# A change to a kernel

A Trainium2 kernel in raw Bass. Each change is traced through the code before it is run; then its result is given, and at the end why.

## The inputs

From the reference program:

~~~python
kernel_name = 'mk_rec_standalone_d1_rec_r8_9c35a6'
_drawn_inputs = setup_inputs
def setup_inputs(seed: int=0):
    np.random.seed(seed)
    _w = jnp.asarray
    def _rec_inputs():
        import jax
        import jax.numpy as jnp
        _rk = jax.random.key(seed)
        r_goods = -6.35064e-05 + 0.99983 * jax.random.normal(jax.random.fold_in(_rk, 1), (2048, 200, 32), jnp.float32)
        r_candidate_ad = -0.00499425 + 1.0058 * jax.random.normal(jax.random.fold_in(_rk, 2), (2048, 32), jnp.float32)
        return (r_goods, r_candidate_ad)
    r_goods, r_candidate_ad = _rec_inputs()
    def _L0_rec_setup():
        import jax, jax.numpy as jnp
        import numpy as np
        B, N, K = (1024, 200, 32)
        HID = 36
        IN_DIM = K * (K + 2)
        key = jax.random.key(seed)
        ks = jax.random.split(key, 4)
        candidate_ad = jax.random.normal(ks[0], (B, K), dtype=jnp.float32)
        goods = jax.random.normal(ks[1], (B, N, K), dtype=jnp.float32)
        W1 = jax.random.normal(ks[2], (IN_DIM, HID), dtype=jnp.float32) * (1.0 / np.sqrt(IN_DIM))
        b1 = jnp.zeros((HID,), dtype=jnp.float32)
        W2 = jax.random.normal(ks[3], (HID, 1), dtype=jnp.float32) * (1.0 / np.sqrt(HID))
        b2 = jnp.zeros((1,), dtype=jnp.float32)
        return {'candidate_ad': candidate_ad, 'goods': goods, 'W1': W1, 'b1': b1, 'W2': W2, 'b2': b2}
    _L0_rec_all = _L0_rec_setup()
    _L0_rec_in = {k: v for k, v in _L0_rec_all.items() if k in ('W1', 'b1', 'W2', 'b2')}
    del _L0_rec_all
    return {'r_goods': r_goods, 'r_candidate_ad': r_candidate_ad, 'L0_rec_W1': _L0_rec_in['W1'], 'L0_rec_b1': _L0_rec_in['b1'], 'L0_rec_W2': _L0_rec_in['W2'], 'L0_rec_b2': _L0_rec_in['b2']}
def setup_inputs(seed=0):
    import zlib
    import numpy as np
    out = dict(_drawn_inputs(seed))
    spreads = {'L0_rec_b1': (0.0, 0.352)}
    factors = {}
    for name, (base, spread) in spreads.items():
        noise = np.random.default_rng([zlib.crc32(name.encode()), seed]).standard_normal(out[name].shape)
        drawn = base * np.exp(spread * noise) if base else spread * noise
        out[name] = jnp.asarray(drawn.astype(out[name].dtype))
    for name, factor in factors.items():
        out[name] = (out[name] * factor).astype(out[name].dtype)
    return out
~~~

## The kernel

This version passes the check below. Lines that stand in the diff are not repeated here, as marked.

~~~python
from contextlib import ExitStack
import concourse.bass as bass
from concourse import mybir
F32 = mybir.dt.float32
BF16 = mybir.dt.bfloat16
ALU = mybir.AluOpType
ACT = mybir.ActivationFunctionType
# ... lines 8 to 40 stand in the diff
            return ctx.enter_context(nc.sbuf_tensor(name, shape, dt))
        def ps(name, shape):
# ... lines 43 to 326 stand in the diff
    from concourse.bass_utils import run_bass_kernel_spmd
    f32 = np.float32
    w1 = np.asarray(L0_rec_W1)
# ... lines 330 to 379 stand in the diff
~~~

## The check

Each version is built for the chip and then run in the instruction-level simulator with its race detector on. The run must end, and the outputs must be finite and agree with the reference within bounds. A version can fail by a data race, a semaphore race, a deadlock, NaN or inf, wrong values, a read of memory that it has not written, or a refusal by the build. The simulator fills memory that was never written with NaN and refuses most reads of bytes that still belong to an earlier tile. The race detector takes semaphore waits and drains, with what follows from them, as order. Queue order serves between TensorE's matmuls and transposes, except in the row-tile case below; on another engine it does not order a compute instruction's write after an earlier compute instruction's read, whatever the distance. It also counts as data races, when nothing orders them, two engines on one PSUM bank and 32-partition quadrant, reads included; two matmuls from different row tiles of one tiling mode into one bank and quadrant; and two Pool instructions in which different Q7 cores both read or both write the same 16 partitions, the cores being counted from each operand's start partition. A wait on an engine's compute instruction covers its earlier compute instructions. Most reads of SBUF or PSUM bytes last written under another tensor's name are refused, padding included.

## Change 1, to the kernel above

~~~diff
--- before.py
+++ after.py
@@ -8,33 +8,38 @@
 P = 128
 B, N, K, H = 2048, 200, 32, 36
 Q = 4
-S = 4
-HM = 32
-HR = H - HM
-TILE_B = Q * S
-TILES = B // TILE_B
-BLOCK = 8
-PAIRS = BLOCK // 2
-BLOCKS = TILES // BLOCK
-GROUPS = TILES * S
-UNROLL = 2 * BLOCK
-TURNS = TILES // UNROLL
+HALF_H = H // 2
+ROWS = 3 * H + HALF_H
+DUO_B = 7
+U = 4
+DUOS = 294
+UNITS = 2 * DUOS
+TILES = UNITS // U
+BLOCK = 4
+COL_TILES = 4
+DUOS_C = BLOCK * U // 2 // COL_TILES
+SLOTS = 16
+TURNS = TILES // SLOTS
+REST = TILES - TURNS * SLOTS
+TURN_BLOCKS = SLOTS // BLOCK
+BLOCKS = TURNS * TURN_BLOCKS
+ACT_SLOTS = 8
 BD_SLOTS = 4
-LAG = 12
+SUM_LAG = 2
+LAG = 9
 PARTS = 3
-LOAD_AHEAD = 4
+CUT_AT = BLOCK + 2
+MOVE_AT = 15
+STORE = 8
 W1_CHUNKS = 6
 BANK = 512
 C_QMASK = 0
-C_B1M = C_QMASK + Q
-C_B1R = C_B1M + 1
-C_B2 = C_B1R + 1
+C_B1 = C_QMASK + Q
+C_B2 = C_B1 + 2
 C_W1B = C_B2 + 1
-C_W1AM = C_W1B + H
-C_W1AR = C_W1AM + P
-C_W2M = C_W1AR + 2 * HM
-C_W2R = C_W2M + 2 * S * 32
-C_ALL = C_W2R + 32
+C_W1A = C_W1B + H
+C_W2 = C_W1A + 2 * P
+C_ALL = C_W2 + DUOS_C * 2 * 32
 def build(nc, goods_t, cand_t, w1_outer, small, spread, out_t):
     with ExitStack() as ctx:
         def sb(name, shape, dt=F32):
@@ -43,284 +48,277 @@
             return ctx.enter_context(nc.psum_tensor(name, shape, F32))
         def sem(name):
             return ctx.enter_context(nc.semaphore(name))
-        goods = sb("goods", [P, UNROLL, S, N])
-        act = sb("act", [P, UNROLL, S, N])
-        act_rest = sb("act_rest", [P, UNROLL // 2, N])
-        wb = sb("wb", [P, H, GROUPS])
-        bd_main = sb("bd_main", [P, BD_SLOTS, S, Q, HM])
-        bd_rest = sb("bd_rest", [P, BD_SLOTS, S, 2, Q, HR])
+        goods = sb("goods", [P, SLOTS, U, N])
+        act = sb("act", [P, ACT_SLOTS, U, N])
+        wb = sb("wb", [P, H, DUOS, 2])
+        bd = sb("bd", [P, BD_SLOTS, U, ROWS])
         consts = sb("consts", [P, C_ALL])
-        spread_sb = sb("spread_sb", [PARTS * 32, 2 * S, P], BF16)
-        bias_main = sb("bias_main", [P, GROUPS])
-        bias_rest = sb("bias_rest", [P, TILES // 2])
+        spread_sb = sb("spread_sb", [PARTS * 32, DUOS_C * 2, P], BF16)
+        bias = sb("bias", [P, DUOS, 2])
         wsum = sb("wsum", [P, N])
         left = sb("left", [P, N])
         parts = sb("parts", [P, PARTS, N], BF16)
-        stack = sb("stack", [PARTS * 32, 2, PAIRS, N], BF16)
-        out_stage = sb("out_stage", [P, 2, BLOCK * S])
-        act_flat = act[:, :, :, :].rearrange("p u s n -> p (u s n)")
+        stack = sb("stack", [PARTS * 32, 2, COL_TILES, N], BF16)
+        out_stage = sb("out_stage", [P, SLOTS * U])
+        act_flat = act[:, :, :, :].rearrange("p t u n -> p (t u n)")
         w1_bd = act_flat[:, 0:H * P].rearrange("p (h c) -> p h c", h=H)
-        cand = act_flat[:, H * P:H * P + GROUPS]
+        cand = act_flat[:, H * P:H * P + UNITS].rearrange("p (a d) -> p a d", a=2)
         qmask = consts[:, C_QMASK:C_QMASK + Q]
-        b1_main = consts[:, C_B1M:C_B1M + 1]
-        b1_rest = consts[:, C_B1R:C_B1R + 1]
+        b1 = consts[:, C_B1:C_B1 + 2]
         b2 = consts[:, C_B2:C_B2 + 1]
         w1_goods = consts[:, C_W1B:C_W1B + H]
-        w1a_main = consts[:, C_W1AM:C_W1AM + P]
-        w1a_rest = consts[:, C_W1AR:C_W1AR + 64].rearrange("p (t c) -> p t c", t=2)
-        w2_main = consts[:, C_W2M:C_W2M + 2 * S * 32].rearrange("p (v c) -> p v c", v=2 * S)
-        w2_rest = consts[:, C_W2R:C_W2R + 32]
+        w1_cand = consts[:, C_W1A:C_W1A + 2 * P].rearrange("p (a c) -> p a c", a=2)
+        w2 = consts[:, C_W2:C_ALL].rearrange("p (v c) -> p v c", c=32)
+        bias_flat = bias[:, :, :].rearrange("p d a -> p (d a)")
         z_ps = [[ps(f"z_ps{a}{b}", [P, BANK]) for b in range(2)] for a in range(2)]
-        rest_ps = ps("rest_ps", [P, BANK])
-        w_ps = ps("w_ps", [P, BANK])
+        w_ps = [ps(f"w_ps{a}", [P, BANK]) for a in range(2)]
         spread_ps = [ps(f"spread_ps{a}", [P, BANK]) for a in range(2)]
         wb_ps = [z_ps[0][0], z_ps[0][1], z_ps[1][0], z_ps[1][1]]
         consts_loaded = sem("consts_loaded")
         cand_loaded = sem("cand_loaded")
         spread_loaded = sem("spread_loaded")
         w1_loaded = [sem(f"w1_loaded{i}") for i in range(W1_CHUNKS)]
-        goods_loaded = [sem(f"goods_loaded{i}") for i in range(UNROLL)]
-        stack_loaded = [sem(f"stack_loaded{m}") for m in range(PAIRS)]
-        out_stored = sem("out_stored")
+        goods_loaded = [sem(f"goods_loaded{i}") for i in range(SLOTS)]
+        stack_loaded = [sem(f"stack_loaded{m}") for m in range(COL_TILES)]
+        out_stored = [sem(f"out_stored{i}") for i in range(SLOTS // STORE)]
         wb_made = sem("wb_made")
-        wb_kept_dve = sem("wb_kept_dve")
-        wb_kept_act = sem("wb_kept_act")
+        wb_kept = [sem("wb_kept0"), sem("wb_kept1")]
         bias_made = sem("bias_made")
         bias_kept = sem("bias_kept")
-        bd_zeroed = sem("bd_zeroed")
         bd_ready = sem("bd_ready")
         z_done = sem("z_done")
-        rest_done = sem("rest_done")
         act_done = sem("act_done")
-        act_rest_done = sem("act_rest_done")
-        w_done = sem("w_done")
-        w_read = sem("w_read")
+        w_made = sem("w_made")
+        w_kept = sem("w_kept")
         part_step = sem("part_step")
         spread_done = sem("spread_done")
         pooled = sem("pooled")
         block = ctx.enter_context(nc.Block())
         def turns(eng, step):
-            for u in range(UNROLL):
+            for u in range(SLOTS):
                 step(0, u)
             with eng.Fori(1, TURNS) as turn:
-                for u in range(UNROLL):
+                for u in range(SLOTS):
                     step(turn, u)
         def reached(turn, u, least):
-            return not isinstance(turn, int) or UNROLL * turn + u >= least
-        def stack_dmas(eng, turn, v, pairs):
-            k = 2 * turn + v // BLOCK
-            eng.wait_ge(part_step, 4 * k + 4)
-            for m in pairs:
-                for part in range(PARTS):
-                    eng.dma_start(stack[32 * part:32 * part + 32, (v // BLOCK) % 2, m, :],
-                                  parts[32 * m:32 * m + 32, part, :]).then_inc(stack_loaded[m], 16)
+            return not isinstance(turn, int) or SLOTS * turn + u >= least
         @block.sync
         def _(sp):
-            sp.dma_start(cand, cand_t[:, :]).then_inc(cand_loaded, 16)
+            sp.dma_start(cand, cand_t[:, :, :]).then_inc(cand_loaded, 16)
             step_h = H // W1_CHUNKS
             for c in range(W1_CHUNKS):
                 sp.dma_start(w1_bd[:, c * step_h:(c + 1) * step_h, :],
                              w1_outer[:, c * step_h:(c + 1) * step_h, :]).then_inc(w1_loaded[c], 16)
-            def store(turn, v):
-                k = 2 * turn + v // BLOCK
-                sp.wait_ge(pooled, 2 * BLOCK * k + 2 * BLOCK)
-                sp.dma_start(out_t[:, bass.ds(BLOCK * S * k, BLOCK * S)],
-                             out_stage[:, (v // BLOCK) % 2, :]).then_inc(out_stored, 16)
-            def step(turn, u):
-                if u % BLOCK == 5 and reached(turn, u, 13):
-                    stack_dmas(sp, turn, u - 13, range(0, 2))
-                if u == BLOCK and reached(turn, u, UNROLL):
-                    store(turn, -UNROLL)
-                if u == UNROLL - 1 and reached(turn, u, UNROLL):
-                    store(turn, -BLOCK)
-                if reached(turn, u, UNROLL):
-                    sp.wait_ge(pooled, 2 * (UNROLL * turn + u - UNROLL) + 2)
+            def move(k, half):
+                sp.wait_ge(part_step, 3 * k + 3)
+                for m in range(COL_TILES):
+                    sp.dma_start(stack[:, half, m, :], parts[32 * m:32 * m + 32, :, :]).then_inc(stack_loaded[m], 16)
+            def moves(turn, u):
+                first = u - MOVE_AT
+                if first % BLOCK == 0 and reached(turn, u, MOVE_AT):
+                    move(TURN_BLOCKS * turn + first // BLOCK, (first // BLOCK) % 2)
+            def store(turn, offset, tiles):
+                tile = SLOTS * turn + offset
+                sp.wait_ge(pooled, 2 * (tile + tiles))
+                sp.dma_start(out_t[:, bass.ds(U * tile, U * tiles)],
+                             out_stage[:, U * offset:U * (offset + tiles)]).then_inc(out_stored[offset // STORE], 16)
+            def step(turn, u):
+                moves(turn, u)
+                if u % STORE == STORE - 1 and reached(turn, u, SLOTS):
+                    store(turn - 1, u + 1 - STORE, STORE)
+                if reached(turn, u, SLOTS):
+                    sp.wait_ge(pooled, 2 * (SLOTS * turn + u - SLOTS) + 2)
                 sp.dma_start(goods[:, u, :, :].rearrange("p s n -> p (s n)"),
-                             goods_t[:, bass.ds(UNROLL * turn + u, 1), :].rearrange("p o n -> p (o n)")
+                             goods_t[:, bass.ds(SLOTS * turn + u, 1), :].rearrange("p o n -> p (o n)")
                              ).then_inc(goods_loaded[u], 16)
             turns(sp, step)
-            stack_dmas(sp, TURNS, 5 - 13, range(0, 2))
-            store(TURNS, -16)
-            store(TURNS, -8)
-            sp.wait_ge(out_stored, 16 * BLOCKS)
+            for u in range(REST):
+                step(TURNS, u)
+            for u in range(REST, MOVE_AT + 1):
+                moves(TURNS, u)
+            store(TURNS - 1, 0, STORE)
+            store(TURNS - 1, STORE, STORE)
+            store(TURNS, 0, REST)
+            sp.wait_ge(out_stored[0], 16 * (TURNS + 1))
+            sp.wait_ge(out_stored[1], 16 * TURNS)
         @block.gpsimd
         def _(pool):
-            nc.gpsimd.memset(bd_rest[:, :, :, :, :, :].rearrange("p a s t q h -> p (a s t q h)"), 0.0).then_inc(bd_zeroed, 1)
-            pool.wait_ge(bd_zeroed, 1)
             pool.wait_ge(consts_loaded, 16)
-            pool.wait_ge(wb_kept_dve, H // 2)
-            pool.wait_ge(wb_kept_act, H // 2)
+            pool.wait_ge(wb_kept[0], H)
+            pool.wait_ge(wb_kept[1], H)
             def step(turn, u):
                 slot = u % BD_SLOTS
+                tile = SLOTS * turn + u
                 if reached(turn, u, BD_SLOTS):
-                    pool.wait_ge(rest_done, UNROLL * turn + u - BD_SLOTS + 1)
-                for lo, n, dst in ((0, HM, bd_main[:, slot, :, :, :]),
-                                   (HM, HR, bd_rest[:, slot, :, u % 2, :, :])):
-                    src = wb[:, lo:lo + n, bass.ds(S * (UNROLL * turn + u), S)].rearrange("p h s -> p s h")
+                    pool.wait_ge(z_done, 2 * (tile - BD_SLOTS) + 2)
+                src = wb[:, :, bass.ds(U // 2 * tile, U // 2), :].rearrange("p h d a -> p (d a) h")
+                nc.gpsimd.tensor_tensor(
+                    bd[:, slot, :, 0:3 * H].rearrange("p u (q h) -> p u q h", q=3),
+                    src.unsqueeze(2).broadcast_to([P, U, 3, H]),
+                    qmask[:, 0:3].unsqueeze(1).unsqueeze(3).broadcast_to([P, U, 3, H]), ALU.mult).then_inc(bd_ready, 1)
+                for a in range(2):
+                    src = wb[:, HALF_H * a:HALF_H * (a + 1), bass.ds(U // 2 * tile, U // 2), a]
                     nc.gpsimd.tensor_tensor(
-                        dst, src.unsqueeze(2).broadcast_to([P, S, Q, n]),
-                        qmask.unsqueeze(1).unsqueeze(3).broadcast_to([P, S, Q, n]), ALU.mult).then_inc(bd_ready, 1)
+                        bd[:, slot, a::2, 3 * H:ROWS], src.rearrange("p h d -> p d h"),
+                        qmask[:, 3:4].unsqueeze(1).broadcast_to([P, U // 2, HALF_H]), ALU.mult).then_inc(bd_ready, 1)
             turns(pool, step)
+            for u in range(REST):
+                step(TURNS, u)
         @block.tensor
         def _(pe):
             pe.wait_ge(cand_loaded, 16)
             for h in range(H):
                 if h % (H // W1_CHUNKS) == 0:
                     pe.wait_ge(w1_loaded[h // (H // W1_CHUNKS)], 16)
-                if h >= 4:
-                    pe.wait_ge(wb_kept_act if h % 2 else wb_kept_dve, h // 2 - 1)
-                nc.tensor.matmul(wb_ps[h % 4][:, :], w1_bd[:, h, :], cand,
-                                 start=True, stop=True).then_inc(wb_made, 1)
+                for a in range(2):
+                    if h >= 2:
+                        pe.wait_ge(wb_kept[a], h - 1)
+                    nc.tensor.matmul(wb_ps[2 * (h % 2) + a][:, 0:DUOS], w1_bd[:, h, :], cand[:, a, :],
+                                     start=True, stop=True).then_inc(wb_made, 1)
             pe.wait_ge(consts_loaded, 16)
-            nc.tensor.matmul(w_ps[:, :], w1a_main, cand, start=True, stop=True)
-            cand_v = cand.rearrange("p (m t s) -> p m t s", t=2, s=S)
-            for s in range(S):
-                for t in range(2):
-                    last = nc.tensor.matmul(rest_ps[32 * s:32 * s + 32, 0:TILES // 2], w1a_rest[:, t, :],
-                                            cand_v[:, :, t, s], start=(t == 0), stop=(t == 1))
-            last.then_inc(bias_made, 1)
+            for a in range(2):
+                nc.tensor.matmul(spread_ps[a][:, 0:DUOS], w1_cand[:, a, :], cand[:, a, :],
+                                 start=True, stop=True).then_inc(bias_made, 1)
             pe.wait_ge(spread_loaded, 16)
             pe.wait_ge(bias_kept, 2)
-            def row_sums(turn, u):
-                v = u - BLOCK
-                k = 2 * turn + v // BLOCK
-                s0 = UNROLL * turn + u
-                pe.wait_ge(act_done, 2 * s0)
-                pe.wait_ge(act_rest_done, BLOCK // 2 * (k + 1))
-                if not isinstance(k, int) or k >= 1:
-                    pe.wait_ge(w_read, k)
-                for t in range(2):
-                    for s in range(S):
-                        for m in range(PAIRS):
-                            nc.tensor.matmul(w_ps[32 * m:32 * m + 32, 0:N], w2_main[:, S * t + s, :],
-                                             act[:, (v + 2 * m + t) % UNROLL, s, :],
-                                             start=(t == 0 and s == 0), stop=False)
-                for m in range(PAIRS):
-                    last = nc.tensor.matmul(w_ps[32 * m:32 * m + 32, 0:N], w2_rest,
-                                            act_rest[:, ((v + 2 * m) % UNROLL) // 2, :], start=False, stop=True)
-                last.then_inc(w_done, 1)
-            def spread_step(turn, v):
-                t8 = v % BLOCK
-                k = 2 * turn + v // BLOCK
-                tile = UNROLL * turn + v
-                if t8 % 2 == 0:
-                    pe.wait_ge(stack_loaded[t8 // 2], 16 * PARTS * (k + 1))
+            def row_sums(turn, v, a, tiles=2):
+                tile = SLOTS * turn + v
+                k = TURN_BLOCKS * turn + v // BLOCK
+                if a == 0:
+                    pe.wait_ge(act_done, 2 * (tile + tiles))
+                    if v % BLOCK == 0 and (not isinstance(k, int) or k >= 2):
+                        pe.wait_ge(w_kept, 2 * (k - 1))
+                d = v % BLOCK // 2
+                short = isinstance(tile, int) and tile + 2 > TILES
+                for m in range(U // 2 * tiles):
+                    last = nc.tensor.matmul(w_ps[v // BLOCK % 2][32 * m:32 * m + 32, 0:N], w2[0:ROWS, 2 * d + a, :],
+                                            act[0:ROWS, (v + m // 2) % ACT_SLOTS, m % 2 * 2 + a, :],
+                                            start=(d == 0 and a == 0),
+                                            stop=(a == 1 and (d == DUOS_C - 1 or isinstance(tile, int)
+                                                              and tile + 2 * tiles > TILES)),
+                                            skip_group_check=True)
+                last.then_inc(w_made, 1)
+            def spread_half(turn, v, half):
+                k = TURN_BLOCKS * turn + v // BLOCK
+                tile = SLOTS * turn + v
+                m, d = v % 2 * 2 + half, v % BLOCK // 2
+                if v % BLOCK < 2:
+                    pe.wait_ge(stack_loaded[m], 16 * (k + 1))
+                if not isinstance(tile, int) or tile >= 1:
+                    pe.wait_ge(pooled, 2 * (tile - 1) + half + 1)
+                for a in range(2):
+                    last = nc.tensor.matmul(spread_ps[half][:, N * a:N * a + N], spread_sb[:, 2 * d + a, :],
+                                            stack[:, (v // BLOCK) % 2, m, :], start=True, stop=True)
+                last.then_inc(spread_done, 1)
+            def products(turn, u, half):
+                tile = SLOTS * turn + u
+                if half == 0:
+                    pe.wait_ge(goods_loaded[u], 16 * (turn + 1))
+                    pe.wait_ge(bd_ready, 3 * tile + 3)
+                if reached(turn, u, 2):
+                    pe.wait_ge(act_done, 2 * (tile - 2) + half + 1)
+                for a in range(2):
+                    last = nc.tensor.matmul(z_ps[u % 2][half][0:ROWS, N * a:N * a + N],
+                                            bd[:, u % BD_SLOTS, 2 * half + a, :], goods[:, u, 2 * half + a, :],
+                                            start=True, stop=True)
+                last.then_inc(z_done, 1)
+            def step(turn, u):
                 for half in range(2):
-                    if not isinstance(tile, int) or tile >= 1:
-                        pe.wait_ge(pooled, 2 * (tile - 1) + half + 1)
-                    for s in range(2 * half, 2 * half + 2):
-                        last = nc.tensor.matmul(spread_ps[half][:, N * (s % 2):N * (s % 2) + N],
-                                                spread_sb[:, S * (t8 % 2) + s, :],
-                                                stack[:, (v // BLOCK) % 2, t8 // 2, :], start=True, stop=True)
-                    last.then_inc(spread_done, 1)
-            def step(turn, u):
-                tile = UNROLL * turn + u
-                slot = u % BD_SLOTS
-                pe.wait_ge(goods_loaded[u], 16 * (turn + 1))
-                pe.wait_ge(bd_ready, 2 * tile + 2)
+                    if reached(turn, u, LAG):
+                        spread_half(turn, u - LAG, half)
+                    products(turn, u, half)
+                if reached(turn, u, SUM_LAG):
+                    row_sums(turn, u - 2 - u % 2, u % 2)
+            turns(pe, step)
+            for u in range(REST):
+                step(TURNS, u)
+            row_sums(TURNS, 0, 1)
+            for a in range(2):
+                row_sums(TURNS, 2, a, tiles=1)
+            for u in range(REST, LAG + REST):
                 for half in range(2):
-                    if reached(turn, u, 2):
-                        pe.wait_ge(act_done, 2 * (tile - 2) + half + 1)
-                    for s in range(2 * half, 2 * half + 2):
-                        last = nc.tensor.matmul(z_ps[u % 2][half][:, N * (s % 2):N * (s % 2) + N],
-                                                bd_main[:, slot, s, :, :].rearrange("p q h -> p (q h)"),
-                                                goods[:, u, s, :], start=True, stop=True)
-                    last.then_inc(z_done, 1)
-                if u % 2 == 0 and reached(turn, u, 2):
-                    pe.wait_ge(act_rest_done, UNROLL // 2 * turn + u // 2)
-                for s in range(S):
-                    last = nc.tensor.matmul(rest_ps[32 * s:32 * s + 32, 0:N],
-                                            bd_rest[:, slot, s, :, :, :].rearrange("p t q h -> p (t q h)"),
-                                            goods[:, u, s, :], start=(u % 2 == 0), stop=(u % 2 == 1))
-                last.then_inc(rest_done, 1)
-                if u % BLOCK == 0 and reached(turn, u, BLOCK):
-                    row_sums(turn, u)
-                if reached(turn, u, LAG):
-                    spread_step(turn, u - LAG)
-            turns(pe, step)
-            row_sums(TURNS, 0)
-            for u in range(LAG):
-                spread_step(TURNS, u - LAG)
+                    spread_half(TURNS, u - LAG, half)
         @block.scalar
         def _(sc):
             sc.dma_start(consts[:, :], small[:, :]).then_inc(consts_loaded, 16)
             sc.dma_start(spread_sb[:, :, :], spread[:, :, :]).then_inc(spread_loaded, 16)
             sc.wait_ge(consts_loaded, 16)
-            for h in range(1, H, 2):
-                sc.wait_ge(wb_made, h + 1)
-                nc.scalar.activation(wb[:, h, :], wb_ps[h % 4][:, :], ACT.Identity,
-                                     bias=w1_goods[:, h:h + 1]).then_inc(wb_kept_act, 1)
+            for h in range(H):
+                sc.wait_ge(wb_made, 2 * h + 2)
+                nc.scalar.activation(wb[:, h, :, 1], wb_ps[2 * (h % 2) + 1][:, 0:DUOS], ACT.Identity,
+                                     bias=w1_goods[:, h:h + 1]).then_inc(wb_kept[1], 1)
             sc.wait_ge(bias_kept, 2)
-            def step(turn, u):
-                tile = UNROLL * turn + u
-                if u % BLOCK == 0 and reached(turn, u, UNROLL):
-                    sc.wait_ge(w_done, 2 * turn + u // BLOCK - 1)
+            def keep(k, bank, made=BLOCK):
+                sc.wait_ge(w_made, BLOCK * k + made)
+                if not isinstance(k, int) or k >= 1:
+                    for m in range(COL_TILES):
+                        sc.wait_ge(stack_loaded[m], 16 * k)
+                nc.scalar.activation(wsum[:, :], w_ps[bank][:, 0:N], ACT.Identity, bias=b2).then_inc(w_kept, 1)
+                nc.scalar.activation(parts[:, 0, :], w_ps[bank][:, 0:N], ACT.Identity, bias=b2).then_inc(w_kept, 1)
+            def step(turn, u):
+                tile = SLOTS * turn + u
+                if u % 4 == 0 and reached(turn, u, ACT_SLOTS):
+                    sc.wait_ge(w_made, tile + 4 - ACT_SLOTS)
                 for half in range(2):
                     sc.wait_ge(z_done, 2 * tile + half + 1)
-                    for s in range(2 * half, 2 * half + 2):
-                        last = nc.scalar.activation(act[:, u, s, :],
-                                                    z_ps[u % 2][half][:, N * (s % 2):N * (s % 2) + N], ACT.Sigmoid,
-                                                    bias=bias_main[:, bass.ds(S * tile + s, 1)])
+                    for a in range(2):
+                        last = nc.scalar.activation(act[0:ROWS, u % ACT_SLOTS, 2 * half + a, :],
+                                                    z_ps[u % 2][half][0:ROWS, N * a:N * a + N], ACT.Sigmoid,
+                                                    bias=bias_flat[0:ROWS, bass.ds(U * tile + 2 * half + a, 1)])
                     last.then_inc(act_done, 1)
-                if u % 2 == 1:
-                    sc.wait_ge(rest_done, tile + 1)
-                    nc.scalar.activation(act_rest[:, u // 2, :], rest_ps[:, 0:N], ACT.Sigmoid,
-                                         bias=bias_rest[:, bass.ds(UNROLL // 2 * turn + u // 2, 1)]
-                                         ).then_inc(act_rest_done, 1)
-                if u % BLOCK == 1 and reached(turn, u, BLOCK + 1):
-                    stack_dmas(sc, turn, u - BLOCK - 1, range(2, PAIRS))
+                first = u + 1 - CUT_AT
+                if first % BLOCK == 0 and reached(turn, u, CUT_AT - 1):
+                    keep(TURN_BLOCKS * turn + first // BLOCK, first // BLOCK % 2)
             turns(sc, step)
-            stack_dmas(sc, TURNS, -BLOCK, range(2, PAIRS))
+            for u in range(REST):
+                step(TURNS, u)
+            keep(BLOCKS, 0, REST + 1)
         @block.vector
         def _(dve):
             dve.wait_ge(consts_loaded, 16)
-            for h in range(0, H, 2):
-                dve.wait_ge(wb_made, h + 1)
-                nc.vector.tensor_scalar(wb[:, h, :], wb_ps[h % 4][:, :], w1_goods[:, h:h + 1], None,
-                                        ALU.add).then_inc(wb_kept_dve, 1)
-            dve.wait_ge(bias_made, 1)
-            nc.vector.tensor_scalar(bias_main[:, :], w_ps[:, :], b1_main, None, ALU.add).then_inc(bias_kept, 1)
-            nc.vector.tensor_scalar(bias_rest[:, :], rest_ps[:, 0:TILES // 2], b1_rest, None,
-                                    ALU.add).then_inc(bias_kept, 1)
-            def cut(turn, u):
-                k = 2 * turn + (u - BLOCK) // BLOCK
-                dve.wait_ge(w_done, k + 1)
-                nc.vector.tensor_scalar(wsum[:, :], w_ps[:, 0:N], b2, None, ALU.add).then_inc(w_read, 1)
-                if not isinstance(k, int) or k >= 1:
-                    for m in range(PAIRS):
-                        dve.wait_ge(stack_loaded[m], 16 * PARTS * k)
-                dve.wait_ge(w_read, k + 1)
-                nc.vector.tensor_copy(parts[:, 0, :], wsum[:, :]).then_inc(part_step, 1)
-                dve.wait_ge(part_step, 4 * k + 1)
+            for h in range(H):
+                dve.wait_ge(wb_made, 2 * h + 1)
+                nc.vector.tensor_scalar(wb[:, h, :, 0], wb_ps[2 * (h % 2)][:, 0:DUOS], w1_goods[:, h:h + 1], None,
+                                        ALU.add).then_inc(wb_kept[0], 1)
+            for a in range(2):
+                dve.wait_ge(bias_made, a + 1)
+                nc.vector.tensor_scalar(bias[:, :, a], spread_ps[a][:, 0:DUOS], b1[:, a:a + 1], None,
+                                        ALU.add).then_inc(bias_kept, 1)
+            def cut(k):
+                dve.wait_ge(w_kept, 2 * k + 2)
                 nc.vector.tensor_tensor(left[:, :], wsum[:, :], parts[:, 0, :], ALU.subtract).then_inc(part_step, 1)
-                dve.wait_ge(part_step, 4 * k + 2)
+                dve.wait_ge(part_step, 3 * k + 1)
                 nc.vector.tensor_copy(parts[:, 1, :], left[:, :]).then_inc(part_step, 1)
-                dve.wait_ge(part_step, 4 * k + 3)
+                dve.wait_ge(part_step, 3 * k + 2)
                 nc.vector.tensor_tensor(parts[:, 2, :], left[:, :], parts[:, 1, :],
                                         ALU.subtract).then_inc(part_step, 1)
-            def pool_step(turn, v):
-                t8 = v % BLOCK
-                k = 2 * turn + v // BLOCK
-                tile = UNROLL * turn + v
-                if t8 == 0 and (not isinstance(k, int) or k >= 2):
-                    dve.wait_ge(out_stored, 16 * (k - 1))
+            def pool_tile(turn, v):
+                tile = SLOTS * turn + v
+                if v % STORE == 0 and (not isinstance(tile, int) or tile >= SLOTS):
+                    dve.wait_ge(out_stored[v // STORE % 2], 16 * (turn + v // SLOTS))
                 for half in range(2):
                     dve.wait_ge(spread_done, 2 * tile + half + 1)
-                    for s in range(2 * half, 2 * half + 2):
+                    for a in range(2):
+                        unit = 2 * half + a
+                        column = v % SLOTS * U + unit
                         last = nc.vector.tensor_tensor_reduce(
-                            goods[:, v % UNROLL, s, :], spread_ps[half][:, N * (s % 2):N * (s % 2) + N],
-                            goods[:, v % UNROLL, s, :], 1.0, 0.0, ALU.mult, ALU.add,
-                            out_stage[:, (v // BLOCK) % 2, S * t8 + s:S * t8 + s + 1])
+                            goods[:, v % SLOTS, unit, :], spread_ps[half][:, N * a:N * a + N],
+                            goods[:, v % SLOTS, unit, :], 1.0, 0.0, ALU.mult, ALU.add,
+                            out_stage[:, column:column + 1])
                     last.then_inc(pooled, 1)
             def step(turn, u):
-                if u % BLOCK == 0 and reached(turn, u, BLOCK):
-                    cut(turn, u)
                 if reached(turn, u, LAG):
-                    pool_step(turn, u - LAG)
+                    pool_tile(turn, u - LAG)
+                first = u - CUT_AT
+                if first % BLOCK == 0 and reached(turn, u, CUT_AT):
+                    cut(TURN_BLOCKS * turn + first // BLOCK)
             turns(dve, step)
-            cut(TURNS, 0)
-            for u in range(LAG):
-                pool_step(TURNS, u - LAG)
+            for u in range(LAG + REST):
+                pool_tile(TURNS, u - LAG)
+                if u == CUT_AT - BLOCK:
+                    cut(BLOCKS - 1)
+                if u == CUT_AT - 1:
+                    cut(BLOCKS)
 def kernel(r_goods, r_candidate_ad, L0_rec_W1, L0_rec_b1, L0_rec_W2, L0_rec_b2):
     import numpy as np
     import concourse.bacc as bacc
@@ -330,50 +328,49 @@
     b1 = np.asarray(L0_rec_b1)
     w2 = np.asarray(L0_rec_W2)[:, 0]
     w1_cand, w1_goods, w1_out = w1[:K], w1[K:2 * K], w1[2 * K:].reshape(K, K, H)
-    goods_t = np.ascontiguousarray(
-        np.asarray(r_goods).reshape(TILES, Q, S, N, K).transpose(1, 4, 0, 2, 3)).reshape(P, TILES, S * N)
+    batch_of = np.array([[DUO_B * d + (q if a == 0 else 4 + q if q < 3 else 3) for q in range(Q)]
+                         for d in range(DUOS) for a in range(2)])
+    goods = np.zeros((DUO_B * DUOS, N, K), f32)
+    goods[:B] = np.asarray(r_goods)
+    cands = np.zeros((DUO_B * DUOS, K), f32)
+    cands[:B] = np.asarray(r_candidate_ad)
+    goods_t = np.ascontiguousarray(goods[batch_of].transpose(1, 3, 0, 2)).reshape(P, TILES, U * N)
     cand_t = np.ascontiguousarray(
-        np.asarray(r_candidate_ad).reshape(TILES, Q, S, K).transpose(1, 3, 0, 2)).reshape(P, GROUPS)
+        cands[batch_of].reshape(DUOS, 2, Q, K).transpose(2, 3, 1, 0)).reshape(P, 2, DUOS)
     w1_outer = np.zeros((Q, K, H, Q, K), f32)
-    w1a_main = np.zeros((Q, K, Q, HM), f32)
-    w1a_rest = np.zeros((Q, K, 2, 2, Q, HR), f32)
-    w2_main = np.zeros((Q, HM, 2, S, 2, S, Q), f32)
-    w2_rest = np.zeros((S, 2, Q, HR, 2, S, Q), f32)
+    w1a = np.zeros((Q, K, 2, P), f32)
+    b1c = np.zeros((P, 2), f32)
+    w2c = np.zeros((P, DUOS_C, 2, 32), f32)
     qmask = np.zeros((Q, K, Q), f32)
+    spread = np.zeros((32, PARTS, DUOS_C, 2, Q, K), mybir.dt.np(BF16))
     for q in range(Q):
         w1_outer[q, :, :, q, :] = w1_out.transpose(0, 2, 1)
-        w1a_main[q, :, q, :] = w1_cand[:, :HM]
         qmask[q, :, q] = 1.0
-        for t in range(2):
-            w1a_rest[q, :, t, t, q, :] = w1_cand[:, HM:]
-            for s in range(S):
-                w2_main[q, :, t, s, t, s, q] = w2[:HM]
-                w2_rest[s, t, q, :, t, s, q] = w2[HM:]
+        for a in range(2):
+            hs = slice(0, H) if q < 3 else slice(HALF_H * a, HALF_H * (a + 1))
+            rows = slice(H * q, H * q + H) if q < 3 else slice(3 * H, ROWS)
+            w1a[q, :, a, rows] = w1_cand[:, hs]
+            b1c[rows, a] = b1[hs]
+            for d in range(DUOS_C):
+                batch = DUO_B * d + batch_of[a, q]
+                w2c[rows, d, a, batch] = w2[hs]
+                spread[batch, :, d, a, q, :] = 1.0
     small = np.zeros((P, C_ALL), f32)
-    small[:, C_QMASK:C_B1M] = qmask.reshape(P, Q)
-    small[:, C_B1M] = np.tile(b1[:HM], Q)
-    small[:, C_B1R] = np.tile(b1[HM:], S * 2 * Q)
+    small[:, C_QMASK:C_B1] = qmask.reshape(P, Q)
+    small[:, C_B1:C_B2] = b1c
     small[:, C_B2] = np.asarray(L0_rec_b2)[0]
-    small[:, C_W1B:C_W1AM] = np.tile(w1_goods, (Q, 1))
-    small[:, C_W1AM:C_W1AR] = w1a_main.reshape(P, P)
-    small[:, C_W1AR:C_W2M] = w1a_rest.reshape(P, 64)
-    small[:, C_W2M:C_W2R] = w2_main.reshape(P, 2 * S * 32)
-    small[:, C_W2R:C_ALL] = w2_rest.reshape(P, 32)
-    bf16 = mybir.dt.np(BF16)
-    spread = np.zeros((PARTS, 2, S, Q, 2, S, Q, K), bf16)
-    for t in range(2):
-        for s in range(S):
-            for q in range(Q):
-                spread[:, t, s, q, t, s, q, :] = 1.0
-    spread = spread.reshape(PARTS * 32, 2 * S, P)
+    small[:, C_W1B:C_W1A] = np.tile(w1_goods, (Q, 1))
+    small[:, C_W1A:C_W2] = w1a.reshape(P, 2 * P)
+    small[:, C_W2:C_ALL] = w2c.reshape(P, DUOS_C * 2 * 32)
     nc = bacc.Bacc("TRN2", target_bir_lowering=False, num_devices=1)
     arrays, args = {}, []
     for name, a in (("goods_t", goods_t), ("cand_t", cand_t), ("w1_outer", w1_outer.reshape(P, H, P)),
-                    ("small", small), ("spread", spread)):
+                    ("small", small), ("spread", spread.reshape(PARTS * 32, DUOS_C * 2, P))):
         arrays[name] = a
         args.append(nc.dram_tensor(name, a.shape, mybir.dt.from_np(a.dtype), kind="ExternalInput").ap())
-    out_t = nc.dram_tensor("out_t", (P, GROUPS), F32, kind="ExternalOutput").ap()
+    out_t = nc.dram_tensor("out_t", (P, UNITS), F32, kind="ExternalOutput").ap()
     build(nc, *args, out_t)
     r = run_bass_kernel_spmd(nc, [arrays], core_ids=[0])
-    got = np.asarray(r.results[0]["out_t"]).reshape(Q, K, TILES, S)
-    return np.ascontiguousarray(got.transpose(2, 0, 3, 1)).reshape(B, K)
+    got = np.asarray(r.results[0]["out_t"]).reshape(Q, K, DUOS, 2).transpose(2, 3, 0, 1)
+    batches = np.concatenate((got[:, 0], got[:, 1, 0:3]), axis=1)
+    return np.ascontiguousarray(batches.reshape(DUO_B * DUOS, K)[:B])
~~~

### Trace

1. The diff, hunk by hunk.
 - Constants: ROWS=3·36+18=126, DUOS=294, UNITS=588, TILES=147, SLOTS=16, TURNS=9, REST=3, BLOCK=4, DUOS_C=2, BLOCKS=36.
 - Buffers: `goods`, `act` (8 slots), `wb[P,H,DUOS,2]`, one `bd`, `bias`, `stack`, `out_stage`. PSUM: four z, two `w_ps`, two `spread_ps`.
 - Semaphores: `wb_kept[2]`, `w_made`, `w_kept`, two `out_stored`; the rest-path ones go.
 - SP: one DMA per column tile in `move`, stores of 8 tiles, a tail.
 - Pool: three products per tile. PE: new prologue, row sums in four steps per block, a tail.
 - ACT: odd `wb` units and `keep`. DVE: even units, `cut` with three steps, `pool_tile`.
 - Host: seven batches per duo, new weights and unpacking.

2. Space and views. Bytes per partition are about 51200+25600+84672+8064+1708+1024+2352+800+800+1200+3200+256=180876, far below about 208 KiB. PSUM uses 4+2+2=8 banks. `w1_bd` and `cand` end at 4608+588=5196 of 6400 elements. C_W1A=43, C_W2=299 and C_ALL=427 match 256 and 128 columns.

3. Prologue. `wb_made` is 2h+a+1; DVE waits for 2h+1 and ACT for 2h+2. Bank `2 * (h % 2) + a` is reused at h+2 behind `wb_kept[a]` >= h-1. Pool waits for 36 on each. DVE writes `wb[:, h, :, 0]` and ACT `wb[:, h, :, 1]`: interleaved 4-byte words, disjoint bytes. Could z products hit a bank ACT still reads? They wait for `bd_ready`, behind both `wb_kept` counts. Bias uses `spread_ps[a]`, and PE waits for `bias_kept` 2 before going on. ACT also waits for it before overwriting the `act` aliases of `cand`.

4. Pool. `src` [P,4,36] becomes [P,4,3,36], matching columns 0:108 of `bd`; (d a) has strides 2 and 1, so it merges. The other two write `a::2` and 108:126, shape [P,2,18]. Together all 126 columns of all four units are written. Three increments meet `3 * tile + 3`. Slot reuse waits for z_done 2·(tile-4)+2, both halves of the old tile. All operands are SBUF and start at partition 0.

5. Row sums. Step 2 gives v=0,a=0; step 3 v=0,a=1; steps 4 and 5 give v=2. Thus block k makes `w_made` 4k+4 at step 4k+5. Column tile m takes tile v+m//2, units m%2·2+a. Only d=0,a=0 has start, per quadrant, so four matmuls accumulate. Bank k%2 is rewritten after `w_kept` 2(k-1), which is both reads of keep(k-2). ACT reads the other bank meanwhile. ACT overwrites four `act` slots at tile u after w_made u-4; at u=8 that is 4, block 0 fully read.

6. The short block, k=36. Step(9,2) makes 145, `row_sums(TURNS, 0, 1)` 146, and the two `tiles=1` calls 147 and 148. Keep waits for 144+4=148. Column tiles 0 and 1 receive stop at tile 144 and then more start=False matmuls. Does that break the sum? The Trainium skill, PSUM page, says last_mm has no effect on the bits, so they still accumulate; `skip_group_check=True` is passed. Column tiles 2 and 3 hold only tiles 144/145, and all 32 columns are written.

7. Keep and cut. ACT keep(k) waits for all four `stack_loaded` at 16k. Move k-1 waited for part_step 3k, so the previous reads of `wsum`, `left` and `parts` are finished. Cut(k) waits for w_kept 2k+2, then 3k+1 and 3k+2; three increments per cut agree with move's 3k+3. No two moves overlap on one semaphore, as keep stands between them.

8. Move layout. The destination `stack[:, half, m, :]` is [96,200]; the source `parts[32m:32m+32, :, :]` is [32,3,200]. Both have 19200 elements. Row 3·batch+part results, and host `spread` is (32,PARTS,...), the same order. Only the partition dimension crosses partitions on either side. Could unequal shapes be refused? The DMA page tells of copies whose two sides are split differently, from DRAM to DRAM; it does not settle the builder's shape check here. That remains a risk, not a shown fault.

9. Stack reuse. Move k is at SP step 4k+15, after pooled of tile 4k-2, past block k-2. In the tail move 34 only has pooled of tile 130 from SP, while block 32 ends at tile 131. Does this race? Move 34 waits for cut 34, which DVE runs at u=14 of turn 8 after pooling tile 133; a wait on DVE covers that, and tile 133's spread follows 131's on PE. Move 35 has cut 35 after tile 137; move 36 has cut 36 after tile 140, past block 34's tile 139. All close.

10. Deadlock. Spread of tile 4k is at PE step 4k+9, needing goods through 4k+9. SP reaches move k after pooling of 4k-2, PE step 4k+7, in the preceding block. Keep(k) at ACT step 4k+5 needs move k-1, SP step 4k+11, which needs pooling only to 4k-6, PE step 4k+3. In the tail, keep 35 needs cut 34; keep 36 needs move 35, behind cut 35 after tile 137, whose spread is in PE step(9,2). PE's tail row sums need ACT tile 146, after keep 35. Nothing returns to a later spread.

11. Spread and pool. Tiles 0 and 1 of a block wait for m=0..3 between them. `spread_ps[half]` is rewritten after pooled 2(tile-1)+half+1. Goods slots reload after pooled 2(tile-16)+2. DVE tail u=0..11 gives tiles 135..146; PE tail gives 138..146.

12. Stores. Store [0] runs in turns 1 to 8, then twice: 10, matching TURNS+1. Store [1] runs 8+1=9. Tile 144 waits for out_stored[0] 144, the ninth store, before overwriting columns 0:12. At u=1, v=-8 waits for 16(turn-1), the earlier [1] stores. The last store covers output columns 576:588.

13. Values. Unit a=0 holds local batches 0..3, a=1 holds 4,5,6,3. Batch 3's rows 108:126 carry h 0:18 and 18:36, and w2c adds both. Both units pool it; the host keeps four plus three rows of each duo and cuts 2058 to 2048. Padding is zero. Unused sum rows hold finite b2 against zero spread weights. `act` rows 126 and 127 are neither written nor read.

14. No fault found. The riskiest access is the reshaping move into `stack`; its reuse closes by `sp.wait_ge(part_step, 3 * k + 3)` with the DVE order, and its layout by the host `spread`. The remaining doubt is builder acceptance of its shapes, and continuing after stop. The forecast is a pass.

Verdict before the run: it passes the check (chance of passing: 80 in 100).

### Result

The version passed the check.

## Why change 1 passed

A near version failed with a semaphore race:

~~~text
SemaphoreRace: DVE (I-3429) waits for semaphore $129 out_stored >= 272, which can be met by SP (I-406) (incremented it to 272) and also by SP (I-408) (incremented it to 288): on hardware the wait may pass after either.
~~~

From that version to this one:

~~~diff
--- before.py
+++ after.py
@@ -81,5 +81,5 @@
         goods_loaded = [sem(f"goods_loaded{i}") for i in range(SLOTS)]
         stack_loaded = [sem(f"stack_loaded{m}") for m in range(COL_TILES)]
-        out_stored = sem("out_stored")
+        out_stored = [sem(f"out_stored{i}") for i in range(SLOTS // STORE)]
         wb_made = sem("wb_made")
         wb_kept = [sem("wb_kept0"), sem("wb_kept1")]
@@ -122,5 +122,5 @@
                 sp.wait_ge(pooled, 2 * (tile + tiles))
                 sp.dma_start(out_t[:, bass.ds(U * tile, U * tiles)],
-                             out_stage[:, U * offset:U * (offset + tiles)]).then_inc(out_stored, 16)
+                             out_stage[:, U * offset:U * (offset + tiles)]).then_inc(out_stored[offset // STORE], 16)
             def step(turn, u):
                 moves(turn, u)
@@ -140,5 +140,6 @@
             store(TURNS - 1, STORE, STORE)
             store(TURNS, 0, REST)
-            sp.wait_ge(out_stored, 16 * (SLOTS // STORE * TURNS + 1))
+            sp.wait_ge(out_stored[0], 16 * (TURNS + 1))
+            sp.wait_ge(out_stored[1], 16 * TURNS)
         @block.gpsimd
         def _(pool):
@@ -295,5 +296,5 @@
                 tile = SLOTS * turn + v
                 if v % STORE == 0 and (not isinstance(tile, int) or tile >= SLOTS):
-                    dve.wait_ge(out_stored, 16 * (SLOTS // STORE * (turn - 1) + v // STORE + 1))
+                    dve.wait_ge(out_stored[v // STORE % 2], 16 * (turn + v // SLOTS))
                 for half in range(2):
                     dve.wait_ge(spread_done, 2 * tile + half + 1)
~~~

The riskiest new ordering is reuse of `out_stage`. The near version counted all stores on one `out_stored`. At tile 144 (`turn` 9, `v` 0) its wait was 16·(2·8+0+1)=272, meant for the 17th store, `store(TURNS - 1, 0, STORE)`. The 18th, `store(TURNS - 1, STORE, STORE)`, needs only pooled 288, which tile 143 has already supplied, so its increment can help meet 272. The message names two SP increments, to 272 and 288; matching them to these two stores is likely.

This version gives each half of `out_stage` its own semaphore. `16 * (turn + v // SLOTS)` makes tile 144 wait for 144 on `out_stored[0]`, its ninth store. The tenth, `store(TURNS, 0, REST)`, needs pooled 294, which DVE reaches only after that wait. In turn T the next store of half 0 needs pooled 2·(16T+8), and that of half 1, waited at tile 16T-8, needs 32T: both are past the wait. So no later increment can meet either one.

The deciding rule, that a wait must not be reachable through different increments, comes from the message. The Trainium skill's DMA page agrees: with two DMAs in flight on one semaphore, early engine completions of the later can fill the count. The near version on a chip: not run.

The trace in hindsight. The forecast was right. Step 12 decided it only in part: its counts 10, 9 and 144 recount correctly, but it tested the totals only and never asked whether a later store could meet the wait; the pooled 294 behind the tenth store closes that. Step 3 is false at "Bank `2 * (h % 2) + a` is reused at h+2 behind `wb_kept[a]` >= h-1": at h+2 the wait is for h+1. Step 6 is false at "Column tiles 2 and 3 hold only tiles 144/145": by `(v + m // 2)` they hold tile 145 alone, and tile 144 is in column tiles 0 and 1. Step 13's "`act` rows 126 and 127 are neither written nor read" holds only for the activations and row sums: the prologue writes and reads these rows through the aliases `w1_bd` and `cand`. The byte sum 180876, the tail cuts and moves in step 9 and the row-sum counts hold. The doubts of steps 8 and 14, the unequal DMA shapes and continuing after stop, are settled by the pass. No step rested on left-out lines.

To carry over. When several stores increment one semaphore and a buffer-reuse wait counts them, check that the next store on that semaphore cannot be issued until the wait has passed or the stores that the wait counts have completed; a correct total does not show this.
